# A change to a kernel

A Trainium2 kernel in raw Bass. Each change is traced through the code before it is run; then its result is given, and at the end why.

## The inputs

From the reference program:

~~~python
kernel_name = 'mk_seq_preln_d1_jaxref_r4_2c2511'
_drawn_inputs = setup_inputs
def setup_inputs(seed: int=0):
    np.random.seed(seed)
    _w = jnp.asarray
    def _L0_attn_setup():
        import jax, jax.numpy as jnp
        import numpy as np
        B, N, D = (4, 1024, 256)
        H, DH = (16, 64)
        EPS = 1e-06
        key = jax.random.key(seed)
        ks = jax.random.split(key, 6)
        s = 1.0 / np.sqrt(D)
        return {'x': jax.random.normal(ks[0], (B, N, D), dtype=jnp.float32), 'Wq': jax.random.normal(ks[1], (D, H * DH), dtype=jnp.float32) * s, 'Wk': jax.random.normal(ks[2], (D, H * DH), dtype=jnp.float32) * s, 'Wv': jax.random.normal(ks[3], (D, H * DH), dtype=jnp.float32) * s, 'Wo': jax.random.normal(ks[4], (H * DH, D), dtype=jnp.float32) * s, 'bo': jnp.zeros((D,), dtype=jnp.float32)}
    _L0_attn_in = _L0_attn_setup()
    def _L0_ffn_setup():
        import jax, jax.numpy as jnp
        import numpy as np
        import math
        BETA = 0.9
        THRESHOLD = 1.0
        NUM_STEPS = 5
        ALPHA = 2.0
        @jax.custom_vjp
        def spike_fn(u):
            return (u > 0).astype(u.dtype)
        def _spike_fwd(u):
            return (spike_fn(u), u)
        def _spike_bwd(u, g):
            s = jnp.pi / 2.0 * ALPHA * u
            return (g * (ALPHA / 2.0) / (1.0 + s * s),)
        spike_fn.defvjp(_spike_fwd, _spike_bwd)
        key = jax.random.key(seed)
        k1, k2, k3 = jax.random.split(key, 3)
        n_embd = 256
        x = jax.random.normal(k1, (4, 512, n_embd), dtype=jnp.float32)
        W_fc = jax.random.normal(k2, (4 * n_embd, n_embd), dtype=jnp.float32) / math.sqrt(n_embd)
        W_proj = jax.random.normal(k3, (n_embd, 4 * n_embd), dtype=jnp.float32) / math.sqrt(4 * n_embd)
        return {'x': x, 'W_fc': W_fc, 'W_proj': W_proj}
    _L0_ffn_in = _L0_ffn_setup()
    _d = {'L0_attn_x': _L0_attn_in['x'], 'L0_attn_Wq': _L0_attn_in['Wq'], 'L0_attn_Wk': _L0_attn_in['Wk'], 'L0_attn_Wv': _L0_attn_in['Wv'], 'L0_attn_Wo': _L0_attn_in['Wo'], 'L0_attn_bo': _L0_attn_in['bo'], 'L0_ffn_W_fc': _L0_ffn_in['W_fc'], 'L0_ffn_W_proj': _L0_ffn_in['W_proj']}
    _x0 = _d['L0_attn_x']
    _d['L0_attn_x'] = jax.random.normal(jax.random.fold_in(jax.random.key(seed), 1), (4, 2048, 256), dtype=_x0.dtype)
    del _x0
    return _d
def setup_inputs(seed=0):
    import zlib
    import numpy as np
    out = dict(_drawn_inputs(seed))
    spreads = {'L0_attn_bo': (0.0, 0.1)}
    factors = {'L0_attn_Wq': 3.478}
    for name, (base, spread) in spreads.items():
        noise = np.random.default_rng([zlib.crc32(name.encode()), seed]).standard_normal(out[name].shape)
        drawn = base * np.exp(spread * noise) if base else spread * noise
        out[name] = jnp.asarray(drawn.astype(out[name].dtype))
    for name, factor in factors.items():
        out[name] = (out[name] * factor).astype(out[name].dtype)
    return out
~~~

## The kernel

This version passes the check below. Parts that the changes do not touch are left out, as marked.

~~~python
from contextlib import ExitStack
import concourse.bass as bass
import numpy as np
from concourse import mybir
ACT = mybir.ActivationFunctionType
ALU = mybir.AluOpType
AX = mybir.AxisListType
F32 = mybir.dt.float32
F16 = mybir.dt.float16
P = 128
HI, LO = 0, 1
PRODUCTS = ((HI, HI), (HI, LO), (LO, HI))
# ... lines 13 to 15 left out
QK_SCALE = 16.0
FC_SCALE = 16.0
PROJ_SCALE = 256.0
QN_SCALE = 256.0
M_SCALE = 64.0
# ... lines 21 to 24 left out
        for _ in range(steps):
# ... lines 26 to 40 left out
def at(chunk, u):
    return chunk + u // 4, u % 4
def wait_past(eng, sem, count):
    if isinstance(count, int) and count <= 0:
        return
    eng.wait_ge(sem, count)
# ... lines 47 to 51 left out
def build(nc, x_in, Wq_in, Wk_in, Wv_in, Wo_in, bo_in, Wfc_in, Wproj_in, out):
    B, N, D = x_in.shape
    HD = Wq_in.shape[1]
    F = Wfc_in.shape[0]
    DH = 64
    H = HD // DH
    C2 = D // P
    PAIRS = HD // P
    FB = F // P
    TILES = B * N // P
    CHUNKS = TILES // 4
    BATCH_CHUNKS = CHUNKS // B
    HALF = 512
# ... lines 65 to 70 left out
    with ctx:
        def sb(name, shape, dt):
            return ctx.enter_context(nc.sbuf_tensor(name, shape, dt))
        def sem(name):
            return ctx.enter_context(nc.semaphore(name))
        def sems(name, n):
            return [sem(f"{name}{i}") for i in range(n)]
        wq = sb("wq", [P, 2, C2, HD], F16)
        wfcT = sb("wfcT", [P, 2, FB * C2, P], F16)
        wpT = sb("wpT", [P, 2, C2 * FB, P], F16)
        m_all = sb("m_all", [P, B * 2 * PAIRS * D], F16)
        stage = m_all[:, :].bitcast(F32).rearrange("p (w n) -> p w n", w=4)
        ks_all = sb("ks_all", [P, B * HD], F32)
        wnat = ks_all[:, :].bitcast(F16).rearrange("p (w h n) -> p w h n", w=2, h=2)
        qT = sb("qT", [P, 4, 2 * PAIRS, P], F16)
        kacc = qT[:, :, :, :].rearrange("p a b c -> p (a b c)").bitcast(F32).rearrange("p (b n) -> p b n", b=B)
        h = sb("h", [P, 2, 2, FB, HALF], F16)
# ... lines 88 to 95 stand in the diff
        kvT = h_f[:, :, :].rearrange("p a b -> p (a b)").rearrange("p (r j n) -> p r j n", r=2, j=PAIRS)
        h_r = sb("h_r", [P, 2, HALF], F32)
        feat = sb("feat", [P, 2, HD], F32)
        feat16 = sb("feat16", [P, 2, 2, HD], F16)
        xnat = sb("xnat", [P, 4, 2, D], F16)
        xT = sb("xT", [P, 4, 2 * C2, P], F16)
# ... lines 102 to 105 left out
        bo_all = sb("bo_all", [P, D], F32)
# ... lines 107 to 114 left out
        zsum = sb("zsum", [P, 2, H], F32)
        zeps = sb("zeps", [P, 2, H], F32)
        rz = sb("rz", [P, 2, H], F32)
        rk = sb("rk", [P, PAIRS], F32)
        rks = sb("rks", [P, B, PAIRS], F32)
        proj = ctx.enter_context(nc.psum_tensor("proj", [P, 2, HD], F32))
# ... lines 121 to 127 stand in the diff
        xa_loaded = sems("xa_loaded", 4)
        xnT_ready = sems("xnT_ready", 4)
        xnT_spilled = sems("xnT_spilled", 4)
        k_proj, k_neg, k_exp, k_elu = sem("k_proj"), sem("k_neg"), sem("k_exp"), sem("k_elu")
        k_hi, k_lo = sem("k_hi"), sem("k_lo")
# ... lines 133 to 141 stand in the diff
        q_proj, q_neg, q_exp, q_elu = sem("q_proj"), sem("q_neg"), sem("q_exp"), sem("q_elu")
        q_ks, q_z, q_zeps, q_rz = sem("q_ks"), sem("q_z"), sem("q_zeps"), sem("q_rz")
        q_norm, q_hi, q_lo = sem("q_norm"), sem("q_hi"), sem("q_lo")
        qT_ready = sems("qT_ready", 4)
        o_done, x_biased, x2_done = sem("o_done"), sem("x_biased"), sem("x2_done")
        xn2T_ready = sems("xn2T_ready", 4)
        f1_done, h_relu, h_sq, h_hi, h_lo = (sem(n) for n in ("f1_done", "h_relu", "h_sq", "h_hi", "h_lo"))
        f2_done = sem("f2_done")
        spike_steps = sem("spike_steps")
# ... lines 151 to 158 left out
        ln1, ln2 = LayerNorm("ln1"), LayerNorm("ln2")
        block = ctx.enter_context(nc.Block())
        def live(c, u=0):
            return not isinstance(c, int) or 0 <= 4 * c + u < TILES
        def rows(c, u):
            return bass.ds((4 * c + u) * P, P)
        def x2_at(c, u):
            return x2[:, bass.ds((c % 4) * (4 * D) + u * D, D)]
        def m_at(c, part, j):
# ... lines 168 to 173 stand in the diff
                body(first, b)
                end = first + BATCH_CHUNKS - (b == B - 1)
                with eng.Fori(first + 1, end) as c:
                    body(c, None)
            body(CHUNKS - 1, None)
            body(CHUNKS, None)
        def chunks(eng, body):
            for s in range(4):
                body(s, s % 2)
            with eng.Fori(0, (CHUNKS - 4) // 2) as i:
                body(2 * i + 4, 0)
# ... lines 185 to 203 stand in the diff
                wait_apart(sp, xnT_spilled[u], 16 * c, met)
                sp.dma_start_transpose(xT[:, u, :, :], xnat[:, u, :, :].rearrange("p h d -> p (h d)")
                                       ).then_inc(xnT_ready[u], 16)
            def spill_xn(c, u):
                wait_apart(sp, xnT_ready[u], 16 * (c + 1), met)
                sp.dma_start(xT_spill[rows(c, u), :], xT[:, u, :, :].rearrange("p a b -> p (a b)")
                             ).then_inc(xnT_spilled[u], 16)
# ... lines 211 to 226 stand in the diff
                    if live(*at(c, u + 6)):
# ... lines 228 to 252 stand in the diff
            def load_xT(c, u):
                wait_apart(sp, q_proj, 4 * c + u - 3, met)
                sp.dma_start(xT[:, u, :, :].rearrange("p a b -> p (a b)"), xT_spill[rows(c, u), :]
                             ).then_inc(xT_loaded[u], 16)
            def load_x_b(c, u):
                wait_apart(sp, x2_done, 4 * c + u - 3, met)
# ... lines 259 to 278 left out
            def b_chunk(s, par):
                for t in range(4):
                    if live(*at(s, t - 5)):
                        c, u = at(s, t - 5)
                        turn_xn2(c, u, (par + (t - 5) // 4) % 2)
                    if live(*at(s, t + 3)):
                        load_xT(*at(s, t + 3))
                    if live(s, t):
                        load_x_b(s, t)
                    if live(*at(s, t - 15)):
# ... lines 289 to 295 stand in the diff
            with sp.Fori(0, (CHUNKS - 6) // 2) as i:
                b_chunk(2 * i + 4, 0)
                b_chunk(2 * i + 5, 1)
            for s in range(CHUNKS - 2, CHUNKS + 4):
                b_chunk(s, s % 2)
            for u in range(4):
                sp.wait_ge(out_stored[u], 16 * CHUNKS)
        @block.tensor
        def _(pe):
            def project(slot, u, w):
                for half in range(2):
                    n = 0
                    for c2 in range(C2):
                        for left, right in PRODUCTS:
                            n += 1
                            mm = pe.matmul(proj[:, slot, half * HALF:(half + 1) * HALF], xT[:, u, left * C2 + c2, :],
# ... lines 312 to 318 left out
            def g_tile(c, u, first):
                pe.wait_ge(k_lo, 4 * c + u + 1)
                for c2 in range(C2):
                    for half in range(2):
                        for n, (left, right) in enumerate(PRODUCTS):
                            mm = pe.matmul(acc[:, c2 * 2 + half, :], xnat[:, u, left, c2 * P:(c2 + 1) * P],
# ... lines 325 to 327 left out
            def a_chunk(c, b):
                for u in range(4):
                    if live(*at(c, u + 1)):
                        k_tile(*at(c, u + 1))
                    if live(*at(c, u - 1)):
                        first = b is not None and u == 1
                        if first:
                            wait_past(pe, g_copied, 4 * b)
                        g_tile(*at(c, u - 1), first)
# ... lines 337 to 350 stand in the diff
                elif kind == "kv":
                    for j in range(4 * i, 4 * i + 4):
                        for c2 in range(C2):
# ... lines 354 to 360 stand in the diff
                mm.then_inc(chain_full, 1)
            def q_tile(c, u):
                pe.wait_ge(xT_loaded[u], 16 * (c + 1))
                wait_past(pe, q_elu, 4 * c + u - 1)
                project(u % 2, u, wq).then_inc(q_proj, 1)
            def o_tile(c, u):
                pe.wait_ge(qT_ready[u], 16 * (c + 1))
                wait_past(pe, x2_done, 4 * c + u)
                n = 0
                for j in range(PAIRS):
                    for left, right in PRODUCTS:
                        n += 1
                        mm = pe.matmul(acc[:, 0, 0:D], qT[:, u, left * PAIRS + j, :], m_at(c, right, j),
                                       start=(n == 1), stop=(n == PAIRS * len(PRODUCTS)))
                mm.then_inc(o_done, 1)
            def f1_block(c, par, f):
# ... lines 377 to 381 left out
                for c2 in range(C2):
                    for left, right in PRODUCTS:
                        n += 1
                        mm = pe.matmul(acc[:, 2 + f % 2, :], wfcT[:, left, f * C2 + c2, :], xn2T[:, par, right * C2 + c2, :],
                                       start=(n == 1), stop=(n == C2 * len(PRODUCTS)))
                mm.then_inc(f1_done, 1)
# ... lines 388 to 441 stand in the diff
                act.wait_ge(ln.stats, 4 * c + u + 1)
                act.activation(logv[:, u:u + 1], mv[:, u, 1:2], ACT.Ln, bias=eps[:, :]).then_inc(ln.log, 1)
                act.wait_ge(ln.log, 4 * c + u + 1)
                act.activation(seed[:, u:u + 1], logv[:, u:u + 1], ACT.Exp, scale=-0.5).then_inc(ln.seed, 1)
            def xn_hi(ln, c, u):
                act.wait_ge(ln.norm, 4 * c + u + 1)
                act.activation(xnat[:, u, HI, :], xn[:, u % 2, :], ACT.Copy).then_inc(ln.hi, 1)
# ... lines 449 to 457 left out
            def k_hi_tile(c, u):
                act.wait_ge(k_elu, 4 * c + u + 1)
                wait_past(act, g_done, 4 * c + u - 1)
                act.activation(feat16[:, u % 2, HI, :], feat[:, u % 2, :], ACT.Copy).then_inc(k_hi, 1)
            def copy_g(b):
                act.wait_ge(g_done, 4 * BATCH_CHUNKS * (b + 1))
# ... lines 464 to 502 stand in the diff
                exp_part(u % 2, u, q_neg, q_exp, 4 * c + u + 1)
            def q_hi_tile(c, u):
                act.wait_ge(q_norm, 4 * c + u + 1)
# ... lines 506 to 508 left out
                act.activation(feat16[:, u % 2, HI, :], feat[:, u % 2, :], ACT.Copy).then_inc(q_hi, 1)
            def xn_hi_b(c, u):
                wait_past(act, xn2T_ready[u], 16 * c)
                xn_hi(ln2, c, u)
            def relu_block(c, f):
                act.wait_ge(f1_done, FB * c + f + 1)
                wait_past(act, h_sq, FB * c + f - 1)
                act.activation(h_r[:, f % 2, :], acc[:, 2 + f % 2, :], ACT.Relu,
                               scale=1.0 / FC_SCALE ** 2).then_inc(h_relu, 1)
            def h_hi_block(c, par, f):
                act.wait_ge(h_sq, FB * c + f + 1)
                wait_past(act, f2_done, 4 * (c - 1))
# ... lines 521 to 542 stand in the diff
            act.wait_ge(w_split, 16)
            chunks(act, b_chunk)
        @block.vector
        def _(dve):
            def ln_stats(ln, src, c, u):
                dve.bn_stats(bn6[:, u, :], src).then_inc(ln.bn, 1)
                wait_apart(dve, ln.bn, 4 * c + u + 1, (consts_ready, 3))
                dve.bn_aggr(mv[:, u, :], bn6[:, u, :]).then_inc(ln.stats, 1)
            def ln_steps(ln, src, c, u):
# ... lines 552 to 560 left out
                dve.tensor_scalar(r1, q, 1.5, r0, ALU.add, ALU.mult).then_inc(ln.newton, 1)
                yield
                dve.wait_ge(ln.newton, n + 3)
                dve.tensor_scalar(xn[:, u % 2, :], src, mv[:, u, 0:1], r1, ALU.subtract, ALU.mult).then_inc(ln.norm, 1)
            def xn_lo(ln, c, u):
                dve.wait_ge(ln.hi, 4 * c + u + 1)
                dve.tensor_tensor(xnat[:, u, LO, :], xn[:, u % 2, :], xnat[:, u, HI, :], ALU.subtract).then_inc(ln.lo, 1)
# ... lines 568 to 586 stand in the diff
            def norm_a(c, u):
                return ln_steps(ln1, x_t[:, u, :], c, u)
            def k_lo_tile(c, u):
                dve.wait_ge(k_hi, 4 * c + u + 1)
                dve.tensor_tensor(feat16[:, u % 2, LO, :], feat[:, u % 2, :], feat16[:, u % 2, HI, :],
# ... lines 592 to 672 stand in the diff
                    wait_past(dve, out_ready, 4 * c + u)
                    dve.tensor_scalar(spikes[:, :], y, level, None, ALU.is_gt).then_inc(spike_steps, 1)
                else:
                    dve.wait_ge(spike_steps, n)
                    dve.scalar_tensor_tensor(out=spikes[:, :], in0=y, scalar=level, in1=spikes[:, :],
                                             op0=ALU.is_gt, op1=ALU.add).then_inc(spike_steps, 1)
            def write_out(c, u):
                dve.wait_ge(spike_steps, 5 * (4 * c + u) + 5)
                wait_past(dve, out_stored[u], 16 * c)
                dve.scalar_tensor_tensor(out=out_t[:, u, :], in0=spikes[:, :], scalar=1.0 / len(THRESHOLDS),
                                         in1=x2_at(c, u), op0=ALU.mult, op1=ALU.add).then_inc(out_ready, 1)
            def q_steps(c, u):
                slot, n = u % 2, 4 * c + u
                heads = feat[:, slot, :].rearrange("p (h d) -> p h d", h=H)
                dve.wait_ge(q_exp, n + 1)
# ... lines 688 to 693 stand in the diff
                dve.tensor_reduce(zsum[:, slot, :], heads, AX.X, ALU.add).then_inc(q_z, 1)
                yield
                dve.wait_ge(q_z, n + 1)
                dve.tensor_scalar(zeps[:, slot, :], zsum[:, slot, :], Z_EPS * QK_SCALE ** 2, 1.0 / QN_SCALE,
                                  ALU.add, ALU.mult).then_inc(q_zeps, 1)
# ... lines 699 to 703 left out
            def residual(c, u):
                dve.wait_ge(o_done, 4 * c + u + 1)
                dve.wait_ge(x_biased, 4 * c + u + 1)
                dve.scalar_tensor_tensor(out=x2_at(c, u), in0=acc[:, 0, 0:D], scalar=1.0 / (QN_SCALE * M_SCALE),
                                         in1=x_t[:, u, :], op0=ALU.mult, op1=ALU.add).then_inc(x2_done, 1)
            def stats_b(c, u):
                wait_apart(dve, x2_done, 4 * c + u + 1, (consts_ready, 3))
                ln_stats(ln2, x2_at(c, u), c, u)
            def square_block(c, f):
                dve.wait_ge(h_relu, FB * c + f + 1)
                wait_past(dve, h_lo, FB * c + f - 3)
# ... lines 715 to 725 stand in the diff
                        write_out(*at(s, t - 14))
                    c, u = at(s, t - 4)
                    norm = ln_steps(ln2, x2_at(c, u), c, u) if live(c, u) else iter(())
                    c, quarter = at(s, t - 9)
                    for k in range(2):
                        next(norm, None)
                        if live(c, quarter):
                            square_block(c, 2 * quarter + k)
                    for _ in norm:
                        pass
                    if live(*at(s, t - 3)):
                        residual(*at(s, t - 3))
                    if live(*at(s, t - 4)):
                        xn_lo(ln2, *at(s, t - 4))
                    if live(*at(s, t - 3)):
                        stats_b(*at(s, t - 3))
# ... lines 742 to 746 left out
        def _(pool):
# ... lines 748 to 771 left out
            def b_chunk(s, par):
                for t in range(4):
                    if live(*at(s, t - 2)):
                        q_lo_tile(*at(s, t - 2))
                        bias_x(*at(s, t - 2))
                    if live(*at(s, t - 1)):
                        normalise_q(*at(s, t - 1))
                    c, quarter = at(s, t - 9)
                    if live(c, quarter):
                        h_lo_block(c, (par + (t - 9) // 4) % 2, 2 * quarter)
                        h_lo_block(c, (par + (t - 9) // 4) % 2, 2 * quarter + 1)
# ... lines 783 to 801 left out
~~~

## The check

Each version is built for the chip and then run in the instruction-level simulator with its race detector on. The run must end, and the outputs must be finite and agree with the reference within bounds. A version can fail by a data race, a semaphore race, a deadlock, NaN or inf, wrong values, a read of memory that it has not written, or a refusal by the build. The simulator fills memory that was never written with NaN and refuses most reads of bytes that still belong to an earlier tile.

## Change 1, to the kernel above

~~~diff
--- before.py
+++ after.py
@@ -88,8 +88,8 @@
         gT = h[:, :, :, :, :].rearrange("p a b c d -> p (a b c d)").bitcast(F32).rearrange(
             "p (b c n) -> p b c n", b=B, c=C2)
         x2 = sb("x2", [P, 16 * D], F32)
-        wv = x2[:, 0:C2 * HD].rearrange("p (c n) -> p c n", c=C2)
-        wo = x2[:, C2 * HD:C2 * HD + PAIRS * D].rearrange("p (j n) -> p j n", j=PAIRS)
+        wo = x2[:, 8 * D:8 * D + PAIRS * D].rearrange("p (j n) -> p j n", j=PAIRS)
+        wv = sb("wv", [P, C2, HD], F32)
         xn2T = sb("xn2T", [P, 2, 2 * C2, HALF], F16)
         wk = xn2T[:, :, :, :].rearrange("p a b c -> p (a b c)").rearrange("p (h c n) -> p h c n", h=2, c=C2)
         h_f = sb("h_f", [P, 4, HALF], F32)
@@ -121,7 +121,8 @@
         acc = ctx.enter_context(nc.psum_tensor("acc", [P, 4, HALF], F32))
         consts_ready = sem("consts_ready")
         kvT_zeroed = sem("kvT_zeroed")
-        w_loaded = {n: sem(f"w_loaded_{n}") for n in ("k", "fc", "proj", "q", "v", "o", "bo")}
+        w_loaded = {n: sem(f"w_loaded_{n}") for n in ("fc", "proj", "q", "v", "o", "bo")}
+        wk_loaded = sems("wk_loaded", 4)
         w_hi = sem("w_hi")
         w_split = sem("w_split")
         w_turned = sems("w_turned", 4)
@@ -133,9 +134,9 @@
         k_added = sem("k_added")
         g_done = sem("g_done")
         g_copied = sem("g_copied")
-        chain_full, chain_free = sem("chain_full"), sem("chain_free")
-        ks_copied, rk_ready, rks_ready = sem("ks_copied"), sem("rk_ready"), sem("rks_ready")
-        kvT_ready = sem("kvT_ready")
+        chain_full = sem("chain_full")
+        chain_free = sem("chain_free")
+        rks_ready = sem("rks_ready")
         m_hi = sem("m_hi")
         xT_loaded = sems("xT_loaded", 4)
         xb_loaded = sems("xb_loaded", 4)
@@ -168,6 +169,10 @@
             return m_all[:, bass.ds((c // BATCH_CHUNKS) * (2 * PAIRS * D) + (part * PAIRS + j) * D, D)]
         def ks_at(c):
             return ks_all[:, bass.ds((c // BATCH_CHUNKS) * HD, HD)]
+        def drains(c):
+            return isinstance(c, int) and c >= CHUNKS - 2
+        def y_at(c, u):
+            return acc[:, 1 - (u % 2 if drains(c) else 0), 0:D]
         def quads(eng, body):
             for b in range(B):
                 first = b * BATCH_CHUNKS
@@ -185,19 +190,54 @@
                 body(2 * i + 5, 1)
             for s in range(CHUNKS, CHUNKS + 4):
                 body(s, s % 2)
-        def chain_jobs(b):
-            return ([("ksum column", b, 0)] + [("kv", b, i) for i in range(2)],
-                    [("m", b, i) for i in range(PAIRS // 2)])
-        (kv0, m0), (kv1, m1), (kv2, m2), (kv3, m3) = (chain_jobs(b) for b in range(B))
-        CHAIN = [[("ksum", b, i) for b in range(B) for i in range(2)], kv0 + kv1, m0 + kv2 + m1, kv3 + m2 + m3]
-        JOBS = [j for part in CHAIN for j in part]
+        def kv_jobs(b):
+            return [("ksum column", b, 0)] + [("kv", b, i) for i in range(2)]
+        def m_jobs(b):
+            return [("m", b, i) for i in range(PAIRS // 2)]
+        CHAIN = {1: [("ksum", b, i) for b in range(B) for i in range(2)], 2: kv_jobs(0) + m_jobs(0)}
+        for b in range(1, B):
+            CHAIN[2 * b + 1], CHAIN[2 * b + 2] = kv_jobs(b), m_jobs(b)
+        JOBS = [job for part in CHAIN.values() for job in part]
+        def chain_part(s, t):
+            part = CHAIN.get(4 * s + t, []) if isinstance(s, int) else []
+            return [(JOBS.index(job), *job) for job in part]
+        def through(*job):
+            return JOBS.index(job) + 1
+        def chain_bank(n):
+            return acc[:, 1 + n % 3, :]
+        def flat(w, part):
+            return w[:, part, :, :].rearrange("p c n -> p (c n)")
+        SPLIT = [("k", QK_SCALE, 0, [flat(wk, part) for part in (HI, LO)]),
+                 ("fc", FC_SCALE, 1, [wnat[:, 0, part, :] for part in (HI, LO)]),
+                 ("proj", PROJ_SCALE, 2, [wnat[:, 1, part, :] for part in (HI, LO)]),
+                 ("q", QK_SCALE, 3, [flat(wq, part) for part in (HI, LO)])]
+        def split_of(b, i):
+            _, scale, place, parts = SPLIT[b]
+            piece = slice(i * HALF, (i + 1) * HALF)
+            return 4 * b + i, stage[:, place, piece], parts[HI][:, piece], parts[LO][:, piece], scale
         @block.sync
         def _(sp):
             met = (xa_loaded[0], 16)
             def load_x(c, u, loaded):
                 sp.dma_start(x_t[:, u, :], x_rows[rows(c, u), :]).then_inc(loaded[u], 16)
-            def load_weight(w, dst, src):
-                sp.dma_start(dst, src).then_inc(w_loaded[w], 16)
+            def load_piece(w, i):
+                blocks, half = slice(2 * i, 2 * i + 2), slice(i % 2 * HALF, (i % 2 + 1) * HALF)
+                if w == "fc":
+                    src = Wfc_in.rearrange("(f p) d -> p f d", p=P)[:, blocks, :]
+                elif w == "o":
+                    src = Wo_in.rearrange("(j p) d -> p j d", p=P)[:, blocks, :]
+                else:
+                    src = {"k": Wk_in, "q": Wq_in, "v": Wv_in, "proj": Wproj_in}[w][i // 2 * P:(i // 2 + 1) * P, half]
+                if w == "v":
+                    dst = wv[:, i // 2, half]
+                elif w == "o":
+                    dst = wo[:, blocks, :]
+                else:
+                    place = [name for name, *_ in SPLIT].index(w)
+                    dst = stage[:, place, i * HALF:(i + 1) * HALF]
+                    if w == "fc":
+                        dst = dst.rearrange("p (f d) -> p f d", f=2)
+                sp.dma_start(dst, src).then_inc(wk_loaded[i] if w == "k" else w_loaded[w], 16)
             def turn_xn(c, u):
                 wait_apart(sp, ln1.lo, 4 * c + u + 1, met)
                 wait_apart(sp, k_proj, 4 * c + u - 3, met)
@@ -211,16 +251,22 @@
             def load_x_a(c, u):
                 wait_apart(sp, ln1.norm, 4 * c + u - 3, met)
                 load_x(c, u, xa_loaded)
-            for u in range(4):
-                load_x(0, u, xa_loaded)
-            load_weight("k", stage[:, 0, :].rearrange("p (c n) -> p c n", c=C2), Wk_in.rearrange("(c p) n -> p c n", p=P))
+            load_x(0, 0, xa_loaded)
+            load_x(0, 1, xa_loaded)
+            for i in range(4):
+                load_piece("k", i)
+            load_x(0, 2, xa_loaded)
+            load_x(0, 3, xa_loaded)
             sp.wait_ge(*met)
             turn_xn(0, 0)
             for u in range(4, 6):
                 load_x_a(*at(0, u))
             turn_xn(0, 1)
             spill_xn(0, 0)
-            def a_chunk(c):
+            def turn_weight(w, part, dst):
+                sp.wait_ge(w_split, 8 + 4 * w)
+                sp.dma_start_transpose(dst[:, part, :, :], wnat[:, w, part, :]).then_inc(w_turned[2 * w + part], 16)
+            def a_chunk(c, loads=(), turns=()):
                 for u in range(4):
                     if live(*at(c, u + 2)):
                         turn_xn(*at(c, u + 2))
@@ -228,25 +274,20 @@
                         load_x_a(*at(c, u + 6))
                     if live(*at(c, u + 1)):
                         spill_xn(*at(c, u + 1))
-            def turn_weight(w, part, dst):
-                sp.wait_ge(w_split, 8 + 4 * w)
-                sp.dma_start_transpose(dst[:, part, :, :], wnat[:, w, part, :]).then_inc(w_turned[2 * w + part], 16)
+                    for w in loads:
+                        load_piece(w, u)
+                    if u < len(turns):
+                        turn_weight(*turns[u])
             a_chunk(0)
-            load_weight("fc", stage[:, 1, :].rearrange("p (f d) -> p f d", f=FB), Wfc_in.rearrange("(f p) d -> p f d", p=P))
-            load_weight("v", wv, Wv_in.rearrange("(c p) n -> p c n", p=P))
-            with sp.Fori(1, 5) as c:
+            a_chunk(1, loads=("fc", "v"))
+            with sp.Fori(2, 6) as c:
                 a_chunk(c)
-            load_weight("proj", stage[:, 2, :].rearrange("p (c f) -> p c f", c=C2), Wproj_in.rearrange("(c p) f -> p c f", p=P))
-            load_weight("o", wo, Wo_in.rearrange("(j p) d -> p j d", p=P))
-            for part in (HI, LO):
-                turn_weight(0, part, wfcT)
-            with sp.Fori(5, 9) as c:
+            a_chunk(6, loads=("proj", "o"), turns=[(0, part, wfcT) for part in (HI, LO)])
+            with sp.Fori(7, 10) as c:
                 a_chunk(c)
-            load_weight("q", stage[:, 3, :].rearrange("p (c n) -> p c n", c=C2), Wq_in.rearrange("(c p) n -> p c n", p=P))
-            load_weight("bo", bo_all[:, :], bo_in.partition_broadcast(P))
-            for part in (HI, LO):
-                turn_weight(1, part, wpT)
-            with sp.Fori(9, 14) as c:
+            a_chunk(10, loads=("q",), turns=[(1, part, wpT) for part in (HI, LO)])
+            sp.dma_start(bo_all[:, :], bo_in.partition_broadcast(P)).then_inc(w_loaded["bo"], 16)
+            with sp.Fori(11, 14) as c:
                 a_chunk(c)
             a_chunk(14)
             a_chunk(15)
@@ -289,7 +330,7 @@
                         store_out(*at(s, t - 15))
                     if live(*at(s, t - 2)):
                         if isinstance(s, int) and 4 * s + t - 2 == 0:
-                            sp.wait_ge(chain_full, len(CHAIN[0]))
+                            sp.wait_ge(chain_full, len(CHAIN[1]))
                         turn_q(*at(s, t - 2))
             for s in range(4):
                 b_chunk(s, s % 2)
@@ -337,14 +378,13 @@
             pe.wait_ge(w_split, 4)
             k_tile(0, 0)
             quads(pe, a_chunk)
-            def chain_job(n):
-                kind, b, i = JOBS[n]
-                bank = acc[:, n % 4, :]
-                wait_past(pe, chain_free, n - 3)
+            def chain_job(n, kind, b, i):
+                bank = chain_bank(n)
+                wait_past(pe, chain_free, n - 2)
                 if kind == "ksum":
                     mm = pe.matmul(bank, ones[:, :], kacc[:, b, i * HALF:(i + 1) * HALF], start=True, stop=True)
                 elif kind == "ksum column":
-                    pe.wait_ge(ks_copied, 2 * (b + 1))
+                    pe.wait_ge(chain_free, through("ksum", b, 1))
                     for j in range(PAIRS):
                         o = b * HD + j * P
                         mm = pe.transpose(bank[:, j:j + 1], ks_all[0:1, o:o + P], ones[0:1, 0:1])
@@ -354,7 +394,7 @@
                             mm = pe.matmul(bank[:, (j % 4) * P:(j % 4 + 1) * P], wv[:, c2, j * P:(j + 1) * P],
                                            gT[:, b, c2, j * P:(j + 1) * P], start=(c2 == 0), stop=(c2 == C2 - 1))
                 else:
-                    pe.wait_ge(kvT_ready, 2 * (b + 1))
+                    pe.wait_ge(chain_free, through("kv", b, 1))
                     for j in (2 * i, 2 * i + 1):
                         mm = pe.matmul(bank[:, (j % 2) * D:(j % 2 + 1) * D], kvT[:, b % 2, j, :], wo[:, j, :],
                                        start=True, stop=True)
@@ -388,54 +428,50 @@
             def f2_tile(c, par, u):
                 if u == 0:
                     pe.wait_ge(h_lo, FB * (c + 1))
-                wait_past(pe, spike_steps, 5 * (4 * c + u))
+                ahead = drains(c) and (c, u) != (CHUNKS - 2, 0)
+                wait_past(pe, spike_steps, 5 * (4 * c + u - ahead))
                 n = 0
                 for f in range(FB):
                     for left, right in PRODUCTS:
                         n += 1
-                        mm = pe.matmul(acc[:, 1, 0:D], h[:, par, left, f, u * P:(u + 1) * P], wpT[:, right, f::FB, :],
+                        mm = pe.matmul(y_at(c, u), h[:, par, left, f, u * P:(u + 1) * P], wpT[:, right, f::FB, :],
                                        start=(n == 1), stop=(n == FB * len(PRODUCTS)))
                 mm.then_inc(f2_done, 1)
             def b_chunk(s, par):
                 for t in range(4):
                     if live(s, t):
                         q_tile(s, t)
+                    for job in chain_part(s, t):
+                        if job[0] == 0:
+                            pe.wait_ge(k_added, TILES + 1)
+                            pe.wait_ge(g_copied, 4 * B)
+                            pe.wait_ge(consts_ready, 2)
+                            pe.wait_ge(w_loaded["v"], 64)
+                            pe.wait_ge(w_loaded["o"], 64)
+                        chain_job(*job)
                     c, quarter = at(s, t - 9)
                     if live(c, quarter):
+                        if isinstance(c, int) and 4 * c + quarter == 0:
+                            pe.wait_ge(chain_free, len(JOBS))
+                            pe.wait_ge(m_hi, B * PAIRS)
+                            for i in range(4):
+                                pe.wait_ge(w_turned[i], 16)
                         f1_block(c, (par + (t - 9) // 4) % 2, 2 * quarter)
                         f1_block(c, (par + (t - 9) // 4) % 2, 2 * quarter + 1)
-                    if live(*at(s, t - 3)):
-                        o_tile(*at(s, t - 3))
+                    c, u = at(s, t - 3)
+                    if live(c, u):
+                        if isinstance(c, int) and 4 * c + u == 0:
+                            pe.wait_ge(chain_free, through("m", 0, PAIRS // 2 - 1))
+                            pe.wait_ge(m_hi, PAIRS)
+                        o_tile(c, u)
                     c, u = at(s, t - 13)
                     if live(c, u):
+                        if isinstance(c, int) and (c, u) == (CHUNKS - 2, 0):
+                            pe.wait_ge(x2_done, TILES)
                         f2_tile(c, (par + (t - 13) // 4) % 2, u)
-            done = 0
             pe.wait_ge(w_split, 16)
             pe.wait_ge(k_elu, TILES)
-            q_tile(0, 0)
-            q_tile(0, 1)
-            pe.wait_ge(k_added, TILES + 1)
-            pe.wait_ge(g_copied, 4 * B)
-            pe.wait_ge(consts_ready, 3)
-            pe.wait_ge(w_loaded["v"], 16)
-            pe.wait_ge(w_loaded["o"], 16)
-            for part, tile_after in ((0, None), (1, 2), (2, 3), (3, None)):
-                for _job in CHAIN[part]:
-                    chain_job(done)
-                    done += 1
-                if tile_after is not None:
-                    q_tile(0, tile_after)
-            pe.wait_ge(chain_free, len(JOBS))
-            for i in range(4):
-                pe.wait_ge(w_turned[i], 16)
-            o_tile(0, 0)
-            for s in range(1, 4):
-                b_chunk(s, s % 2)
-            with pe.Fori(0, (CHUNKS - 4) // 2) as i:
-                b_chunk(2 * i + 4, 0)
-                b_chunk(2 * i + 5, 1)
-            for s in range(CHUNKS, CHUNKS + 4):
-                b_chunk(s, s % 2)
+            chunks(pe, b_chunk)
         @block.scalar
         def _(act):
             def seed_rstd(ln, c, u):
@@ -464,39 +500,48 @@
                 for bank in range(4):
                     act.activation(gT[:, b, bank // 2, bank % 2 * HALF:(bank % 2 + 1) * HALF], acc[:, bank, :],
                                    ACT.Copy).then_inc(g_copied, 1)
+            def split_hi(b, i):
+                n, src, hi, _, scale = split_of(b, i)
+                if b == 0:
+                    act.wait_ge(wk_loaded[i], 16)
+                elif i == 0:
+                    act.wait_ge(w_loaded[SPLIT[b][0]], 64)
+                act.activation(hi, src, ACT.Copy, scale=scale).then_inc(w_hi, 1)
             def xn_hi_a(c, u):
                 wait_past(act, g_done, 4 * c + u - 3)
                 xn_hi(ln1, c, u)
             def a_chunk(c, b):
                 for u in range(4):
-                    if live(*at(c, u + 2)):
-                        seed_rstd(ln1, *at(c, u + 2))
                     if live(*at(c, u - 1)):
                         k_hi_tile(*at(c, u - 1))
+                    if live(*at(c, u + 2)):
+                        xn_hi_a(*at(c, u + 2))
                     if live(c, u):
                         k_exp_tile(c, u)
+                    if live(*at(c, u + 3)):
+                        seed_rstd(ln1, *at(c, u + 3))
+                    if b:
+                        split_hi(b, u)
                     if b and u == 1:
                         copy_g(b - 1)
-                    if live(*at(c, u + 2)):
-                        xn_hi_a(*at(c, u + 2))
             nc.scalar.add_instruction(mybir.InstLoadActFuncSet(
                 act_func_set_id=EXP_LN_SET, name=nc.get_next_instruction_name(), engine=mybir.EngineType.Activation))
             act.wait_ge(consts_ready, 3)
             for u in range(2):
                 seed_rstd(ln1, 0, u)
-            xn_hi_a(0, 0)
-            xn_hi_a(0, 1)
+                xn_hi_a(0, u)
+            for i in range(4):
+                split_hi(0, i)
+            seed_rstd(ln1, 0, 2)
             quads(act, a_chunk)
             copy_g(B - 1)
-            def m_hi_jobs(part):
-                first = sum(len(p) for p in CHAIN[:part])
-                for n, (kind, b, i) in enumerate(CHAIN[part], first):
-                    if kind == "m":
-                        act.wait_ge(chain_full, n + 1)
-                        act.wait_ge(rks_ready, b + 1)
-                        for j in (2 * i, 2 * i + 1):
-                            act.activation(m_at(b * BATCH_CHUNKS, HI, j), acc[:, n % 4, (j % 2) * D:(j % 2 + 1) * D],
-                                           ACT.Copy, scale=rks[:, b, j:j + 1]).then_inc(m_hi, 1)
+            def m_hi_job(n, kind, b, i):
+                if kind == "m":
+                    act.wait_ge(chain_full, n + 1)
+                    act.wait_ge(rks_ready, b + 1)
+                    for j in (2 * i, 2 * i + 1):
+                        act.activation(m_at(b * BATCH_CHUNKS, HI, j), chain_bank(n)[:, (j % 2) * D:(j % 2 + 1) * D],
+                                       ACT.Copy, scale=rks[:, b, j:j + 1]).then_inc(m_hi, 1)
             def q_exp_tile(c, u):
                 act.wait_ge(q_proj, 4 * c + u + 1)
                 wait_past(act, q_lo, 4 * c + u - 1)
@@ -521,22 +566,22 @@
                 act.activation(h[:, par, HI, f, :], h_f[:, f % 4, :], ACT.Copy).then_inc(h_hi, 1)
             def b_chunk(s, par):
                 for t in range(4):
-                    if isinstance(s, int) and s == 0 and t >= 2:
-                        m_hi_jobs(t)
                     if live(*at(s, t - 4)):
                         seed_rstd(ln2, *at(s, t - 4))
                     if live(s, t):
                         q_exp_tile(s, t)
+                    for job in chain_part(s, t):
+                        m_hi_job(*job)
                     c, quarter = at(s, t - 9)
                     if live(c, quarter):
                         relu_block(c, 2 * quarter)
                         relu_block(c, 2 * quarter + 1)
                         h_hi_block(c, (par + (t - 9) // 4) % 2, 2 * quarter)
                         h_hi_block(c, (par + (t - 9) // 4) % 2, 2 * quarter + 1)
+                    if live(*at(s, t - 4)):
+                        xn_hi_b(*at(s, t - 4))
                     if live(*at(s, t - 1)):
                         q_hi_tile(*at(s, t - 1))
-                    if live(*at(s, t - 4)):
-                        xn_hi_b(*at(s, t - 4))
             act.wait_ge(g_done, TILES)
             act.wait_ge(k_lo, TILES)
             act.wait_ge(k_added, TILES + 1)
@@ -568,19 +613,11 @@
             def elu_plus_one(slot, u):
                 return dve.scalar_tensor_tensor(out=feat[:, u % 2, :], in0=proj[:, slot, :], scalar=QK_SCALE,
                                                 in1=feat[:, u % 2, :], op0=ALU.add, op1=ALU.max)
-            split = [0]
-            def split_piece(hi, lo, src, scale):
-                dve.tensor_scalar(hi, src, scale, None, ALU.mult).then_inc(w_hi, 1)
-                split[0] += 1
-                dve.wait_ge(w_hi, split[0])
+            def split_lo(b, i):
+                n, src, hi, lo, scale = split_of(b, i)
+                dve.wait_ge(w_hi, n + 1)
                 dve.scalar_tensor_tensor(out=lo, in0=src, scalar=scale, in1=hi, op0=ALU.mult,
                                          op1=ALU.subtract).then_inc(w_split, 1)
-            flat_k = [wk[:, part, :, :].rearrange("p c n -> p (c n)") for part in (HI, LO)]
-            flat_q = [wq[:, part, :, :].rearrange("p c n -> p (c n)") for part in (HI, LO)]
-            SPLIT = [None,
-                     ("fc", FC_SCALE, 1, [wnat[:, 0, part, :] for part in (HI, LO)]),
-                     ("proj", PROJ_SCALE, 2, [wnat[:, 1, part, :] for part in (HI, LO)]),
-                     ("q", QK_SCALE, 3, flat_q)]
             def stats_a(c, u):
                 wait_apart(dve, xa_loaded[u], 16 * (c + 1), (consts_ready, 3))
                 ln_stats(ln1, x_t[:, u, :], c, u)
@@ -592,81 +629,63 @@
                                   ALU.subtract).then_inc(k_lo, 1)
             def a_chunk(c, b):
                 for u in range(4):
-                    norm = norm_a(*at(c, u + 2)) if live(*at(c, u + 2)) else iter(())
-                    next(norm, None)
+                    if live(*at(c, u + 2)):
+                        for _ in norm_a(*at(c, u + 2)):
+                            pass
+                    if live(*at(c, u + 3)):
+                        stats_a(*at(c, u + 3))
                     if live(*at(c, u - 1)):
                         k_lo_tile(*at(c, u - 1))
-                    next(norm, None)
-                    if b:
-                        name, scale, place, parts = SPLIT[b]
-                        piece = slice(u * HALF, (u + 1) * HALF)
-                        if u == 0:
-                            dve.wait_ge(w_loaded[name], 16)
-                        split_piece(parts[HI][:, piece], parts[LO][:, piece], stage[:, place, piece], scale)
-                    for _ in norm:
-                        pass
+                    if live(*at(c, u + 2)):
+                        xn_lo(ln1, *at(c, u + 2))
                     if live(c, u):
                         dve.wait_ge(k_exp, 4 * c + u + 1)
                         elu_plus_one(u % 2, u).then_inc(k_elu, 1)
-                    if live(*at(c, u + 2)):
-                        xn_lo(ln1, *at(c, u + 2))
-                    if live(*at(c, u + 3)):
-                        stats_a(*at(c, u + 3))
+                    if b:
+                        split_lo(b, u)
             dve.memset(ln16[:, :], float(np.log(QK_SCALE))).then_inc(consts_ready, 1)
             dve.memset(eps[:, :], LN_EPS).then_inc(consts_ready, 1)
             dve.memset(ones[:, :], 1.0).then_inc(consts_ready, 1)
             dve.wait_ge(consts_ready, 3)
-            for u in range(3):
+            for u in range(2):
                 stats_a(0, u)
             for u in range(2):
                 for _ in norm_a(0, u):
                     pass
-            xn_lo(ln1, 0, 0)
-            xn_lo(ln1, 0, 1)
-            dve.wait_ge(w_loaded["k"], 16)
+                xn_lo(ln1, 0, u)
             for i in range(4):
-                piece = slice(i * HALF, (i + 1) * HALF)
-                split_piece(flat_k[HI][:, piece], flat_k[LO][:, piece], stage[:, 0, piece], QK_SCALE)
+                split_lo(0, i)
+            stats_a(0, 2)
             quads(dve, a_chunk)
-            def chain_reads(part):
-                first = sum(len(p) for p in CHAIN[:part])
-                for n, (kind, b, i) in enumerate(CHAIN[part], first):
-                    bank = acc[:, n % 4, :]
-                    dve.wait_ge(chain_full, n + 1)
-                    if kind == "ksum":
-                        o = b * HD + i * HALF
-                        dve.tensor_copy(ks_all[:, o:o + HALF], bank).then_inc(ks_copied, 1)
-                        dve.wait_ge(ks_copied, 2 * b + i + 1)
-                        dve.nop().then_inc(chain_free, 1)
-                    elif kind == "ksum column":
-                        dve.reciprocal(rk[:, :], bank[:, 0:PAIRS]).then_inc(rk_ready, 1)
-                        dve.wait_ge(rk_ready, b + 1)
-                        dve.tensor_scalar(rks[:, b, :], rk[:, :], M_SCALE, None, ALU.mult).then_inc(rks_ready, 1)
-                        dve.wait_ge(rks_ready, b + 1)
-                        dve.nop().then_inc(chain_free, 1)
-                    elif kind == "kv":
-                        if i == 0 and b >= 2:
-                            last_m = max(k for k, j in enumerate(JOBS) if j[:2] == ("m", b - 2))
-                            dve.wait_ge(chain_full, last_m + 1)
-                        src = bank.rearrange("p (j n) -> p j n", j=4)
-                        for head in range(2):
-                            own = slice(head * DH, (head + 1) * DH)
-                            cp = dve.tensor_copy(kvT[own, b % 2, 4 * i:4 * i + 4, own], src[own, :, own])
-                            if head:
-                                cp.then_inc(kvT_ready, 1)
-                        dve.wait_ge(kvT_ready, 2 * b + i + 1)
-                        dve.nop().then_inc(chain_free, 1)
-                    else:
-                        dve.wait_ge(m_hi, PAIRS * b + 2 * i + 2)
-                        dve.wait_ge(rks_ready, b + 1)
-                        for j in (2 * i, 2 * i + 1):
-                            lo = dve.scalar_tensor_tensor(
-                                out=m_at(b * BATCH_CHUNKS, LO, j), in0=bank[:, (j % 2) * D:(j % 2 + 1) * D],
-                                scalar=rks[:, b, j:j + 1], in1=m_at(b * BATCH_CHUNKS, HI, j), op0=ALU.mult, op1=ALU.subtract)
-                        lo.then_inc(chain_free, 1)
+            def chain_read(n, kind, b, i):
+                bank = chain_bank(n)
+                dve.wait_ge(chain_full, n + 1)
+                if kind == "ksum":
+                    o = b * HD + i * HALF
+                    dve.tensor_copy(ks_all[:, o:o + HALF], bank).then_inc(chain_free, 1)
+                elif kind == "ksum column":
+                    dve.reciprocal(rk[:, :], bank[:, 0:PAIRS]).then_inc(chain_free, 1)
+                    dve.wait_ge(chain_free, n + 1)
+                    dve.tensor_scalar(rks[:, b, :], rk[:, :], M_SCALE, None, ALU.mult).then_inc(rks_ready, 1)
+                elif kind == "kv":
+                    if i == 0 and b >= 2:
+                        dve.wait_ge(chain_full, through("m", b - 2, PAIRS // 2 - 1))
+                    src = bank.rearrange("p (j n) -> p j n", j=4)
+                    for head in range(2):
+                        own = slice(head * DH, (head + 1) * DH)
+                        copied = dve.tensor_copy(kvT[own, b % 2, 4 * i:4 * i + 4, own], src[own, :, own])
+                    copied.then_inc(chain_free, 1)
+                else:
+                    dve.wait_ge(m_hi, PAIRS * b + 2 * i + 2)
+                    dve.wait_ge(rks_ready, b + 1)
+                    for j in (2 * i, 2 * i + 1):
+                        lo = dve.scalar_tensor_tensor(
+                            out=m_at(b * BATCH_CHUNKS, LO, j), in0=bank[:, (j % 2) * D:(j % 2 + 1) * D],
+                            scalar=rks[:, b, j:j + 1], in1=m_at(b * BATCH_CHUNKS, HI, j), op0=ALU.mult, op1=ALU.subtract)
+                    lo.then_inc(chain_free, 1)
             def spike_step(c, u, k):
                 n = 5 * (4 * c + u) + k
-                y = acc[:, 1, 0:D]
+                y = y_at(c, u)
                 level = THRESHOLDS[k] * PROJ_SCALE
                 if k == 0:
                     dve.wait_ge(f2_done, 4 * c + u + 1)
@@ -688,6 +707,10 @@
                 elu_plus_one(slot, u).then_inc(q_elu, 1)
                 yield
                 dve.wait_ge(q_elu, n + 1)
+                if isinstance(c, int) and n == 0:
+                    dve.wait_ge(chain_free, through("ksum", 0, 1))
+                if isinstance(c, int) and n == 1:
+                    dve.wait_ge(chain_free, through("ksum", B - 1, 1))
                 dve.tensor_tensor(feat[:, slot, :], feat[:, slot, :], ks_at(c), ALU.mult).then_inc(q_ks, 1)
                 yield
                 dve.wait_ge(q_ks, n + 1)
@@ -715,11 +738,12 @@
                 dve.tensor_tensor(h_f[:, f % 4, :], acc[:, 2 + f % 2, :], h_r[:, f % 2, :], ALU.mult).then_inc(h_sq, 1)
             def b_chunk(s, par):
                 for t in range(4):
-                    if isinstance(s, int) and s == 0:
-                        chain_reads(t)
+                    jobs = chain_part(s, t)
                     q = q_steps(*at(s, t - 1)) if live(*at(s, t - 1)) else iter(())
                     for k in range(5):
                         next(q, None)
+                        for job in jobs[2 * k:2 * k + 2]:
+                            chain_read(*job)
                         if live(*at(s, t - 14)):
                             spike_step(*at(s, t - 14), k)
                     if live(*at(s, t - 14)):
~~~

### Trace

1. Inventory, in diff order.
 - `wv` becomes its own tensor; `wo` stays in `x2`.
 - `w_loaded["k"]` becomes four `wk_loaded`; `ks_copied`, `rk_ready` and `kvT_ready` go.
 - New `drains`, `y_at`: y uses acc banks 1 and 0 for c >= 14.
 - `CHAIN` becomes a dict by step; `chain_bank` uses banks 1 to 3; `SPLIT` moves up.
 - SP: weights load in four pieces, spread over chunks 1, 6, 10.
 - PE: chain jobs run inside `b_chunk`; `consts_ready` wait 3 becomes 2.
 - ACT: takes the hi half of the weight split; phase A and B orders change.
 - DVE: `split_lo`, reordered `a_chunk`, `chain_read`, waits in `q_steps`.

2. Sizes: B=4, D=256, HD=1024, TILES=64, CHUNKS=16. New `wv` is 2*1024*4 = 8192 bytes. The visible tensors: wq, wfcT, wpT 24576; m_all 32768; ks_all and qT 32768; h 32768; x2 16384; xn2T and h_f 16384; h_r 4096; feat and feat16 16384; xnat and xT 8192; bo_all 1024. That is 185344, or 193536 with wv. Left-out x_t, xn, out_t and spikes look like about 11264 more, giving 204800 plus small ones. The Trainium skill's SBUF page gives about 208 KiB usable, 212992. The total cannot be formed exactly, but some 8 KiB remain. Semaphores: four added, four removed.

3. Pieces. k piece i=3: rows 128 to 255, columns 512 to 1023, to stage offset 1536 = 1*1024+512, as (c n) wants. fc piece i: blocks 2i and 2i+1 of 256, offset 512i. `wo[:, 2i:2i+2, :]` and `wv[:, i//2, half]` cover their tensors. Each of fc, proj, q, v, o totals 4*16 = 64, and the waits ask 64; k has a semaphore per piece. Every multi-DMA wait needs the full sum, when the DMAs on its semaphore are in flight together.

4. Split. ACT writes hi at n = 4b+i; DVE waits `w_hi, n + 1`, so lo follows both load and hi. PE's first k_tile waits `w_split, 4`. fc is split at c=4 (loaded at SP chunk 1), proj at 8 (chunk 6), q at 12 (chunk 10). `turn_weight` at chunk 6 needs w_split 8 from c=4; at chunk 10 it needs 12 from c=8. DVE at tile 35 needs x only from SP tile 32, so SP waiting at tile 40 blocks nothing it depends on.

5. Phase A order, iteration n. DVE: norm n+2, stats n+3, k_lo n-1, xn_lo n+2, elu n, split. ACT: k_hi n-1, xn_hi n+2, k_exp n, seed n+3, split_hi, perhaps copy_g. Norm n+2 uses the seed of ACT iteration n-1. For n=0: tile 2's stats and seed come in the prologue. xn_hi n+2 waits g_done n-1, tile n-2, an earlier PE iteration. Is `copy_g` now too late? At n=16b+1, PE's g_tile(4b,0) waits for it; before it ACT needs g tile n-2, k_proj n and stats n+3, none of which needs that g_tile. No cycle. Stats 3 uses a mv slot not yet in use; stats n+3 reuses tile n-1's, whose norm precedes it. Last c=16 only does k_hi, k_lo and g for tile 63.

6. Job numbers: ksum 0-7; batch 0: column 8, kv 9-10, m 11-14; then 15-21, 22-28, 29-35. 36 in all, steps 1 to 8. Bank 1+n%3 was last used by n-3, and `wait_past(pe, chain_free, n - 2)` covers exactly that. Old banks held G: `pe.wait_ge(g_copied, 4 * B)` precedes job 0.

7. Does the `consts_ready` wait of 2 expose `ones`, the third memset? DVE executes `dve.wait_ge(consts_ready, 3)` before every elu, and PE has passed `pe.wait_ge(k_elu, TILES)` before job 0. The memset is ordered through k_elu, and the semaphore already stands at 3 with no later increment. The suspicious constant has no effect.

8. Removed chain waits. ks_all copies now increment chain_free themselves; q tile 0 waits for 2, tile 1 for 8, PE's column for `through("ksum", b, 1)`, 2, 4, 6, 8. kvT: m0 waits chain_free 11, after the second kv read; the copy of head 0 sits before the counted one on the strict-FIFO VectorE queue. rk: `dve.wait_ge(chain_free, n + 1)` precedes its use; the next reciprocal comes after m reads that wait rks_ready. kvT slot 0 for b=2 waits chain_full 15, end of m0.

9. Deadlock at step 2: PE job 14 needs chain_free 12, thus DVE job 11, thus m_hi 2. ACT reaches m_hi after q_exp tile 2, which needs q_proj 3 (issued before the chain) and q_lo 1. Pool's q_lo 0 needs q_hi 0 from ACT step 1, which needs DVE's q_steps 0 from step 1. All earlier. DVE's five slots of two hold 8 and 7 jobs. Step 8 is the same shape with job 35 needing 33.

10. Aliases. m batch b overwrites stage place b: ACT waits `w_split, 16`. qT over kacc: turn_q waits chain_full 8. wo lies in x2 slots of chunks 2 and 3; residual(2,0) is at step 11, its o_done after m3's matmuls at step 8. x2 of chunks 0 and 1 no longer overlaps wv, needed now since residual(0,0) runs at step 3. h over gT and h_f over kvT: f1 at step 9 waits chain_free 36 and m_hi 32 first. ks_all over wnat needs w_turned before DVE's copy; the lines between DVE's phases are left out, and the diff does not touch them.

11. o_tile(0,0) at step 3 waits chain_free 15 and m_hi 8, covering m0's lo and hi; it writes bank 0, outside the chain banks. Later batches are covered by step 9's waits.

12. Drain. c=14 starts at s=17, an int, so PE and DVE agree on the bank. (14,0): bank 1, spike wait 280, plus x2_done 64, so bank 0 has no residual reader left. (14,1), tile 57: bank 0, waits 280. (14,2), tile 58: bank 1, waits 285, tile 56 finished. (15,3): waits 310, tile 61 finished. Correct. x2_done 64 arrives from step 66, before step 69.

13. ACT phase B now does xn_hi(T-4) before q_hi(T-1). Norm T-4 on DVE needs q_steps T-1 (q_exp from step T-1) and relu, already issued; neither needs q_hi T-1. No cycle.

14. Weighing: no fault found. The riskiest access is bank 0 reused for y, closed by `pe.wait_ge(x2_done, TILES)`; second, the lowered `consts_ready`, closed by k_elu. Remaining doubt is unseen lines and space. The forecast is a pass.

Verdict before the run: it passes the check (chance of passing: 84 in 100).

### Result

The version passed the check.

## Why change 1 passed

A near version failed with a semaphore race:

~~~text
SemaphoreRace: Activation (I-5290) waits for semaphore $102 w_loaded_k >= 16, which can be met by SP (I-54) (incremented it to 16) and also by SP (I-57) (incremented it to 64): on hardware the wait may pass after either.
~~~

From that version to this one:

~~~diff
--- before.py
+++ after.py
@@ -122,5 +122,6 @@
         consts_ready = sem("consts_ready")
         kvT_zeroed = sem("kvT_zeroed")
-        w_loaded = {n: sem(f"w_loaded_{n}") for n in ("k", "fc", "proj", "q", "v", "o", "bo")}
+        w_loaded = {n: sem(f"w_loaded_{n}") for n in ("fc", "proj", "q", "v", "o", "bo")}
+        wk_loaded = sems("wk_loaded", 4)
         w_hi = sem("w_hi")
         w_split = sem("w_split")
@@ -237,5 +238,5 @@
                     if w == "fc":
                         dst = dst.rearrange("p (f d) -> p f d", f=2)
-                sp.dma_start(dst, src).then_inc(w_loaded[w], 16)
+                sp.dma_start(dst, src).then_inc(wk_loaded[i] if w == "k" else w_loaded[w], 16)
             def turn_xn(c, u):
                 wait_apart(sp, ln1.lo, 4 * c + u + 1, met)
@@ -428,5 +429,6 @@
                 if u == 0:
                     pe.wait_ge(h_lo, FB * (c + 1))
-                wait_past(pe, spike_steps, 5 * (4 * c + u - drains(c)))
+                ahead = drains(c) and (c, u) != (CHUNKS - 2, 0)
+                wait_past(pe, spike_steps, 5 * (4 * c + u - ahead))
                 n = 0
                 for f in range(FB):
@@ -501,5 +503,8 @@
             def split_hi(b, i):
                 n, src, hi, _, scale = split_of(b, i)
-                act.wait_ge(w_loaded[SPLIT[b][0]], 16 * (i + 1))
+                if b == 0:
+                    act.wait_ge(wk_loaded[i], 16)
+                elif i == 0:
+                    act.wait_ge(w_loaded[SPLIT[b][0]], 64)
                 act.activation(hi, src, ACT.Copy, scale=scale).then_inc(w_hi, 1)
             def xn_hi_a(c, u):
~~~

The likeliest place to break is loading a weight in four DMAs while ACT splits it piece by piece.

All four K pieces are issued back to back by `load_piece("k", i)`. In the near version each added 16 to one `w_loaded["k"]`, and ACT waited `16 * (i + 1)`. The message reports that the first such wait, `w_loaded_k >= 16`, can be met by I-54 (to 16) and also by I-57 (to 64). A count of 16 therefore names no particular piece. The Trainium skill's DMA page supports this for a chip: a transfer's 16 increments come from engines that finish independently, so a later DMA's early completions can fill the count while an earlier one is still landing.

Here `wk_loaded[i] if w == "k"` gives each K piece its own semaphore, and `act.wait_ge(wk_loaded[i], 16)` takes one DMA's full count. For fc, proj and q, `elif i == 0` waits 64, the sum of all four, so only complete arrival meets it. Pieces 1 to 3 follow on ACT's queue behind that wait. DVE's `split_lo` reads the same stage bytes only after `w_hi, n + 1`. PE waits 64 for v and o.

The repair also changes one place that the message does not name. In the near version `f2_tile` for (14, 0) waited for 5*55 = 275 spike steps, which leaves tile 55 unfinished, yet both tiles have y in bank 1. The exception `(c, u) != (CHUNKS - 2, 0)` raises that wait to 280.

The trace in hindsight. The forecast was right. Step 3 decided it: "k has a semaphore per piece" and "Every multi-DMA wait needs the full sum", which are what the near version lacked at the wait that the message names. It gave no reason for the rule, and step 14 ranked bank 0 as riskiest instead. Step 12's wait of 280 for (14, 0) is right, and it rests on the other line that the repair changed. Recounted: 4*16 = 64; 36 chain jobs; column waits 2, 4, 6, 8; `through("kv", 0, 1)` = 11; o_tile waits 15 and 8; the SBUF tensors that step 2 lists, 185344 + 8192 = 193536, to which the printed zsum, zeps, rz, rk and rks add 544 bytes. Step 2's 11264 for unseen tensors was a guess, and step 10 left the ks_all over wnat order to unprinted lines. The pass settles, for the checker, the doubts about space, the lowered `consts_ready` wait and deadlock. Behaviour on a chip: not run.

To carry over. When one load is cut into several DMAs in flight together, check that every wait either has a semaphore of its own DMA or asks for the sum of all of them; a partial sum on a shared semaphore does not say which piece landed.
